# A change to a kernel

A Trainium2 kernel in Tile. Each change is traced through the code before it is run; then its result is given, and at the end why.

## The inputs

From the reference program:

~~~python
kernel_name = 'mk_adj_preln_d4_adj_64_060e91'
~~~

The reference program's inputs, by name, type and shape:

~~~text
x: float32 [4096, 64]
adj: float32 [4096, 4096]
L0_gnn_W: float32 [64, 64]
L0_gnn_b: float32 [64]
L0_gnn_scale: float32 []
L0_gnn_Wq: float32 [64, 64]
L0_gnn_bq: float32 [64]
L0_gnn_scale_q: float32 []
L0_gnn_Wk: float32 [64, 64]
L0_gnn_bk: float32 [64]
L0_gnn_scale_k: float32 []
L0_gnn_att_bias: float32 []
L0_gnn_att_scale: float32 []
L1_gnn_weight: float32 [64, 64]
L1_gnn_bias: float32 [64]
L2_gnn_t: float32 [1]
L3_gnn_W: float32 [64, 128]
~~~

## The kernel

This version passes the check below. Parts that the changes do not touch are left out, as marked.

~~~python
import random
from collections import deque
from contextlib import ExitStack
from types import SimpleNamespace
import concourse.bass as bass
import concourse.tile as tile
from concourse import mybir
from concourse.masks import make_identity
from concourse._compat import with_exitstack
F32 = mybir.dt.float32
BF16 = mybir.dt.bfloat16
FP8 = mybir.dt.float8e4
# ... lines 13 to 18 left out
I32 = mybir.dt.int32
PSUM = bass.MemoryType.PSUM
N = 4096
D = 64
P = 128
NT = N // P
IB = 512
NIB = N // IB
CI = IB // P
CG = 2
NG = NT // CG
QUAD = P // NT
EPS = 1e-5
MAX_NEIGH = 100
LANES = 2
KEPT = P - LANES
# ... lines 35 to 49 left out
):
    nc = tc.nc
    cpool = ctx.enter_context(tc.tile_pool(name="const", bufs=1))
    vec = cpool.tile([P, NV], F32, name="vec")
# ... lines 54 to 56 left out
    w_sb = cpool.tile([P, NW], F32, name="w_sb")
    wxn_sb = cpool.tile([P, 2, D], F32, name="wxn_sb")
# ... lines 59 to 61 left out
    def more_in():
        for s in range(2):
            half = slice(s * D, (s + 1) * D)
            nc.sync.dma_start(out=wxn_sb[half, 0, :], in_=wts[:, W_X : W_X + D])
            nc.sync.dma_start(out=wxn_sb[half, 1, :], in_=wnb[0:D, 0:D])
    one = cpool.tile([P, 1], F32, name="one")
    nc.vector.memset(one, 1.0)
    eps = cpool.tile([P, 1], F32, name="eps")
    nc.vector.memset(eps, EPS)
    eps_up = cpool.tile([P, 1], F32, name="eps_up")
    nc.vector.memset(eps_up, EPS / UP / UP)
    ident = cpool.tile([P, P], F32, name="ident")
    make_identity(nc, ident)
    fold = cpool.tile([P, D], F32, name="fold")
    nc.vector.tensor_tensor(fold, ident[:, 0:D], ident[:, D:P], ALU.add)
    after = cpool.tile([P, P], BF16, name="after")
# ... lines 78 to 83 stand in the diff
    nc.scalar.activation(exp_s, scal[:, 0:3], AF.Exp)
    tried = cpool.tile([P, 1], F32, name="tried")
    nc.scalar.activation(tried, exp_s[:, 0:1], AF.Sqrt)
    att_a = cpool.tile([P, 1], F32, name="att_a")
    att_c = cpool.tile([P, 1], F32, name="att_c")
    nc.vector.reciprocal(att_a, scal[:, 4:5])
    nc.vector.tensor_scalar(att_a, att_a, 2.0, None, ALU.mult)
    nc.vector.tensor_tensor(att_c, att_a, scal[:, 3:4], ALU.add)
    UNIT = 2.0 ** (127 - MAX_NEIGH)
    level = cpool.tile([P, 2], F32, name="level")
    for n, unit in enumerate((UNIT, 1.0)):
        nc.vector.memset(level[0:D, n : n + 1], unit * STEP / UP)
        nc.vector.memset(level[D:P, n : n + 1], unit / UP)
    turn_v = cpool.tile([P, 1], F32, name="turn_v")
    odd = cpool.tile([P, NIB * NT], F32, name="odd")
# ... lines 99 to 103 left out
    def model(general):
        sfx = "_g" if general else ""
        stack = ExitStack()
        def pool(name, bufs, on=stack, **kw):
            return on.enter_context(tc.tile_pool(name=name + sfx, bufs=bufs, **kw))
        HR = 8
# ... lines 110 to 113 left out
        def rows_in(gr):
            r0, n = ROWS[gr]
            for r in range(r0, r0 + n, HR):
                rows = slice(r, r + HR)
                nc.sync.dma_start(out=x_sb[:, rows, :], in_=x[:, rows, :])
        rows_in(0)
        order0 = tuple(reversed(range(NIB)))
# ... lines 121 to 123 left out
        ]
        masks = {}
        def get_mask(mp, ib):
            masks[ib] = mp.tile([P, NT, IB], FP8, name=f"mask{ib}{sfx}")
        loaded = [0]
        def load_masks(n):
            while n and not general and loaded[0] < len(todo) and todo[loaded[0]][0] in masks:
                ib, g = todo[loaded[0]]
                nc.gpsimd.dma_start(out=masks[ib][:, g * CG : (g + 1) * CG, :], in_=adjt[ib, g])
                loaded[0] += 1
                n -= 1
        EARLY = 4
        CHECKED = 3
# ... lines 137 to 142 stand in the diff
        mp0 = pool("mask_a", 1, side="right")
        for ib in order0[:EARLY]:
            get_mask(mp0, ib)
        l0 = ExitStack()
        ck = None if general else pool("ck", 1, l0)
        kpool = pool("kpool", 1, l0)
        fb = kpool.tile([P, NT, D], F32, name="fb" + sfx)
        kt = kpool.tile([P, NT // 2, P], F32, name="kt" + sfx)
        def rows_tile(name, tag, on=epi, bufs=1, dtype=F32):
            return on.tile([P, CI, D], dtype, tag=name, name=f"{name}{tag}{sfx}", bufs=bufs)
# ... lines 153 to 159 stand in the diff
            elif vector:
                nc.vector.tensor_scalar(asb, acc, scale, None, ALU.mult)
            elif isinstance(scale, float):
                nc.scalar.activation(asb, acc, AF.Copy, scale=scale)
            else:
                nc.scalar.activation(asb, acc, AF.Identity, scale=scale)
            return asb
        def turned(asb, b, tag, adding=False):
            shape = (P, CI, D if adding else P)
            if b is None:
                pt = pm.tile(list(shape), F32, tag="pr", name=f"pt{tag}{sfx}")
            else:
                pt = bank(b, f"pt{tag}", shape)
            for c in range(CI):
                part = asb[:, c * P : (c + 1) * P]
                if adding:
                    nc.tensor.matmul(pt[:, c, :], part, fold, start=True, stop=True)
                else:
                    nc.tensor.transpose(pt[:, c, :], part, ident)
            return pt
        def halves_added(to, asb, pt):
            v = asb.rearrange("p (c i) -> p c i", c=CI)
            nc.scalar.copy(v, pt)
            yield
            nc.gpsimd.tensor_tensor(to, v[:, :, 0:D], v[:, :, D:P], ALU.add)
            yield
        def split(h, s2, rows, steps=2):
# ... lines 187 to 192 left out
        def rsqrt(v, tag, on=epi, n=CI, key=""):
            y, a = (small(f"rs_{a}{key}", tag, on, n) for a in "ya")
            nc.vector.tensor_scalar(
                y.bitcast(I32), v.bitcast(I32), -0.5, 1597463007.0, ALU.mult, ALU.add
# ... lines 197 to 203 left out
        def norm(rows, h, tag, table, up=UP):
# ... lines 205 to 238 left out
        def step():
            for job in list(jobs):
                if job[0] is not None and next(job[0], jobs) is jobs:
# ... lines 242 to 247 left out
        ready = {}
        def need(layer, t):
            while t // CI not in ready.setdefault(layer, set()):
                assert jobs
                step()
        def drain():
            while jobs:
                step()
        def block(ib):
            return slice(ib * CI, (ib + 1) * CI)
        def load(stream, ib, g, name):
            at = stream.tile([P, CG, IB], F32, tag="at", name=f"{name}_{ib}_{g}{sfx}")
            nc.sync.dma_start(out=at, in_=adjt[ib, g])
# ... lines 261 to 266 stand in the diff
            k = checks.popleft()
            ib, t = divmod(k, NT)
            if tiles == 2 and k % 2 == 0:
                checks.popleft()
                at = more[0].tile([P, CG, IB], F32, tag="ckw", name=f"ckw_{k}", bufs=more[1])
                nc.sync.dma_start(out=at, in_=adjt[ib, t // CG])
            else:
                at = ck.tile([P, IB], F32, tag="ck", name=f"ck_{k}", bufs=CHECKED)
                nc.sync.dma_start(out=at, in_=adjt[ib, t // CG][:, t % CG, :])
            nc.vector.scalar_tensor_tensor(
                at, at, 0.0, at, ALU.not_equal, ALU.not_equal, accum_out=odd[:, k : k + 1]
            )
# ... lines 279 to 284 left out
        if not general:
# ... lines 286 to 288 left out
        if not general:
# ... lines 290 to 293 left out
        def bias_rows():
# ... lines 295 to 302 left out
            for n in range(3):
                nc.gpsimd.tensor_copy(high, v if n == 0 else left)
                to = total if n == 0 else part
                nc.gpsimd.tensor_scalar(to, high, sel[:, n : n + 1], None, ALU.mult)
# ... lines 307 to 311 left out
        class Listing:
            HOP, TURN, TRIALS = 0.15, 0.12, 2500
            def __init__(self):
                self.parts = []
            def add(self, engine, us, emit, *after, takes=(), frees=None, at=0.0, form=None):
                part = SimpleNamespace(
                    engine=engine, us=us, emit=emit, after=after, takes=takes, frees=frees, at=at,
                    form=form, n=len(self.parts), then=[], place=None,
                )
                for q in after:
                    q.then.append(part)
                self.parts.append(part)
                return part
            def plan(self, names, lead):
                busy, forms, places = {}, {}, dict.fromkeys(names, 0.0)
                at = [part.at for part in self.parts]
                open_ = [len(part.after) for part in self.parts]
                able = [part for part in self.parts if not part.after]
                where, order, last = {}, [], 0.0
                while able:
                    best = None
                    for part in able:
# ... lines 334 to 336 left out
                        t, place = max(at[part.n], free_at), None
# ... lines 338 to 357 left out
                    for q in part.then:
                        at[q.n] = max(at[q.n], end + self.HOP)
# ... lines 360 to 362 left out
                assert len(order) == len(self.parts)
                return last, order, where
            def run(self, names, fill):
                draw = random.Random(1)
                lead = [0.0] * len(self.parts)
# ... lines 368 to 380 left out
        def root(y, a, tag):
            z, q = (small(f"n{b}{tag}", "", pro, a.shape[1]) for b in "zq")
            nc.vector.tensor_scalar(
                z.bitcast(I32), a.bitcast(I32), 0.5, GUESS, ALU.mult, ALU.add
            )
            for share, to in ((SHARE, z), (0.25, y)):
                nc.vector.reciprocal(q, z)
                nc.vector.scalar_tensor_tensor(q, q, share, a, ALU.mult, ALU.mult)
                nc.vector.tensor_tensor(to, q, z, ALU.add)
        tables, flats = [], []
        TURN = ("pm", "pa")
        def turn_tile(part, name, shape=(P, CI, P)):
            on, tag = (pm, "pr") if part.place == "pm" else (pa0, "pa")
            return on.tile(list(shape), F32, tag=tag, name=name + sfx)
        def before0(todo, gr, bias):
# ... lines 396 to 400 left out
            def add(engine, us, emit, *after, **kw):
                return todo.add(engine, us, emit, *after, **kw)
            def rows(u):
                return slice(r0 + u * HR, r0 + (u + 1) * HR)
            def of(u, n=1):
                return slice(u * HR * n, (u + 1) * HR * n)
            def buffer(tag, name, shape):
                return pro.tile(shape, F32, tag=f"{tag}{gr}", name=f"{name}{gr}{sfx}")
            def numbers(name, n=1):
                return small(f"{name}{gr}", "", pro, R * n)
            def begin(_):
                v.st, v.va = numbers("st"), numbers("va")
# ... lines 413 to 425 left out
            def squared(to, frm, part):
                return lambda _: nc.scalar.activation(
                    getattr(v, to)[:, part, :], getattr(v, frm)[:, part, :], AF.Square
# ... lines 429 to 433 left out
            def rooted(_):
                v.rs = numbers("rs")
# ... lines 436 to 443 left out
            at = (6.6, 14.5)[gr]
            last = None
            for u in HALF:
                last = add("DVE", 0.68, mean(u), *([last] if last else []), at=at + 0.9 * u)
# ... lines 448 to 455 left out
            def turned_half(frm, u, name):
                def emit(part):
                    frm_rows = frm(u)
                    pt = turn_tile(part, f"pt_{name}{gr}_{u}", (P, HR // 2, P))
                    for k in range(HR // 2):
                        nc.tensor.transpose(
                            pt[:, k, :],
                            frm_rows[:, 2 * k : 2 * k + 2, :].rearrange("p c d -> p (c d)"), ident,
                        )
                    setattr(v, f"pt{name}{u}", pt)
                return emit
            def laid(to, u, name):
                def emit(_):
                    if to is None:
                        into = kt[:, r0 // 2 : (r0 + R) // 2, :]
                    else:
                        if not hasattr(v, to):
                            setattr(v, to, buffer("B", to, [P, K, P]))
                        into = getattr(v, to)
                    nc.scalar.copy(into[:, u * HK : (u + 1) * HK, :], getattr(v, f"pt{name}{u}"))
                return emit
            def across(frm, name, needs, to, waits=()):
                done = []
                for u in HALF:
                    t = add("PE", 0.7, turned_half(frm, u, name), *needs[u], takes=TURN)
                    done.append(add("ACT", 0.6, laid(to, u, name), t, *waits, frees=t))
                return done
            ht = across(lambda u: v.xc[:, of(u), :], "h", [[x] for x in xn], "ht")
            def product(frm, pairs, n, first, start, name):
                w = n * D
                sets = K if n == 1 else HK
                def emit(_):
                    if start:
                        v.ps = ppro.tile([P, CG, IB], F32, tag="ps", name=f"ps_{name}{gr}{sfx}")
                        for s in range(2):
                            half = slice(s * D, (s + 1) * D)
                            nc.tensor.matmul(
                                v.ps[:, s, 0 : sets * w].rearrange("p (k d) -> p k d", d=w), ones[half, :],
                                brow[half, first : first + w].unsqueeze(1).to_broadcast([D, sets, w]),
                                start=True, stop=False, skip_group_check=True,
                            )
                    for k, pair in pairs:
                        for s in range(2):
                            half = slice(s * D, (s + 1) * D)
                            nc.tensor.matmul(
                                v.ps[:, s, k * w : (k + 1) * w], getattr(v, frm)[half, pair, :],
                                w_sb[half, first : first + w],
                                start=False, stop=True, skip_group_check=True,
# ... lines 504 to 514 left out
            def h_out(u):
                def emit(_):
                    if not hasattr(v, "t"):
                        v.t = buffer("A", "t", [P, 2, K, D])
                    k = slice(u * HK, (u + 1) * HK)
                    nc.scalar.copy(
# ... lines 521 to 527 left out
            def times(name, frm, n):
                def emit(_):
                    sg = numbers(f"sg{name}", n)
# ... lines 531 to 533 left out
            def squares(name, frm, buf, n, j):
                def emit(_):
                    if j == 0:
                        setattr(v, f"sq{name}", buffer(buf, f"sq{name}", [P, R * n, D]))
                    part = slice(j * HR, (j + 1) * HR)
# ... lines 539 to 543 left out
            def time_sums(name, n, scales):
                def emit(_):
                    tm, t2 = numbers(f"tm{name}", n), numbers(f"t2{name}", n)
# ... lines 547 to 556 left out
            def norms(name, n, j):
                def emit(_):
                    if j == 0:
                        setattr(v, f"rr{name}", numbers(f"rr{name}", n))
                    part = slice(j * HR, (j + 1) * HR)
# ... lines 562 to 598 left out
            def h_rows(u):
                def emit(_):
                    k = slice(u * HK, (u + 1) * HK)
# ... lines 602 to 607 left out
            def h_times(u):
                def emit(_):
                    k = slice(u * HK, (u + 1) * HK)
                    nc.scalar.copy(
# ... lines 612 to 619 left out
            def q_out(u):
                def emit(_):
                    if u == 0:
                        v.tq = buffer("C", "tq", [P, len(HALF), 2, 2 * HK, D])
                    nc.scalar.copy(v.tq[:, u].rearrange("p s k d -> p s (k d)"), v.ps)
# ... lines 625 to 635 left out
            def qk_rows(u, j, engine):
                def emit(_):
                    if j == 1 and u == 0:
                        v.kr = buffer("A", "kr", [P, R, D])
                    part = slice(u * 2 * HR, (u + 1) * 2 * HR)
                    r3 = v.rrq[:, part].rearrange("p (s k j) -> p s k j", s=2, j=2)[:, :, :, j]
                    to = v.kr[:, of(u), :] if j else q_sb[:, rows(u), :]
                    engine.tensor_tensor(
                        by_half(to),
# ... lines 645 to 648 left out
            def qk_times(u, j):
                def emit(_):
                    part = slice(u * 2 * HR, (u + 1) * 2 * HR)
                    to = v.kr[:, of(u), :] if j else q_sb[:, rows(u), :]
                    nc.scalar.mul(
                        to[:, :, 0].rearrange("p (k s) -> p s k", s=2),
# ... lines 655 to 670 left out
        def count_constants():
            tmp = epi.tile([P, 2, P], F32, tag="sup", name="tri")
            tri, diag = tmp[:, 0, :], tmp[:, 1, :]
            nc.gpsimd.memset(tri, 1.0)
            nc.gpsimd.affine_select(
                out=tri,
                in_=tri,
                compare_op=ALU.is_gt,
                fill=0.0,
                base=0,
                pattern=[[-1, P]],
                channel_multiplier=1,
            )
            nc.gpsimd.memset(part, 0.0)
# ... lines 685 to 710 stand in the diff
        stream0 = pool("stream0", 1, l0) if general else None
        spare, turn = [], [0]
        edge = [False]
        qts = {}
        def queries_turned(ib, pt):
            for k in range(CI // 2):
                c = ib * CI + 2 * k
                nc.tensor.transpose(
                    pt[:, k, :], q_sb[:, c : c + 2, :].rearrange("p c d -> p (c d)"), ident
                )
        def queries_laid(ib, pt):
            qt = work.tile([P, IB], F32, tag="qt", name=f"qt_{ib}{sfx}", bufs=2)
            to = qt.rearrange("p (k c i) -> p k c i", k=CI // 2, c=2)
            for c in range(2):
                for s in range(2):
                    nc.scalar.copy(
                        to[s * D : (s + 1) * D, :, c, :], pt[c * D : (c + 1) * D, 0 : CI // 2, :]
                    )
            qts[ib] = qt
        def queries(ib):
# ... lines 731 to 734 left out
            pt = pm.tile([P, CI, P], F32, tag="pr", name=f"pq_{ib}{sfx}")
            queries_turned(ib, pt)
            yield
            queries_laid(ib, pt)
        def rows0(ib, asb):
# ... lines 740 to 744 left out
            pt = turned(asb, None, tag)
            yield
            sup = rows_tile("sup", tag)
            yield from halves_added(sup, asb, pt)
# ... lines 749 to 769 left out
        def scores(ib, g):
            turn[0] = (turn[0] + 1) % 3
            on = spare[0] if spare and turn[0] == 0 else pp
            ps = on.tile([P, CG, IB], F32, tag="pp", name=f"ps_{ib}_{g}{sfx}")
            for c in range(CG):
                half = slice(c * D, (c + 1) * D)
# ... lines 776 to 779 left out
        def att_tile(ib, g):
            return work.tile(
                [P, CG, IB], F32, tag="att", name=f"att_{ib}_{g}{sfx}", bufs=ATTS
            )
        def sigmoids(ps, to=None):
            to = ps if to is None else to
            nc.scalar.activation(to, ps, AF.Sigmoid, bias=att_c, scale=att_a)
            return to
        def masked(ib, g, frm, att):
            mask = masks[ib][:, g * CG : (g + 1) * CG, :]
            if general:
                at = load(stream0, ib, g, "at0")
                nc.vector.tensor_tensor(att, frm, at, ALU.mult)
                nc.vector.tensor_scalar(mask, at, 0.0, None, ALU.not_equal, saturate=False)
            else:
                nc.vector.tensor_tensor(att, frm, mask, ALU.mult)
        def gather(acc, lhs, g, rhs, at):
            for c in range(CG):
                t = g * CG + c
                nc.tensor.matmul(
                    acc[c * D : (c + 1) * D, :], lhs[:, t, :], rhs[:, c, :],
                    start=(at == 0), stop=(at == NG - 1), skip_group_check=True,
                )
        def first_rows_and_block():
            listing = Listing()
            add = listing.add
            bias = add("POOL", 8.1, lambda _: bias_rows(), at=6.5)
            for n in range(0 if general else len(todo) * EARLY // NIB * 5 // 8):
                add("POOL", 0.56, lambda _: load_masks(1), at=2.2 * max(n - 5, 0))
            made = [before0(listing, gr, bias) for gr in range(len(ROWS))]
            table = add("ACT", 1.5, lambda _: nc.scalar.activation(tried, tried, AF.Sigmoid), *tables)
            for part in flats:
                part.after += (table,)
                table.then.append(part)
            v = SimpleNamespace(att=[], pt={}, acc=None, at=0)
            asked = {}
            last = NIB - 1
            def turn_q(ib):
                def emit(part):
                    v.pt[ib] = turn_tile(part, f"pq_{ib}")
                    queries_turned(ib, v.pt[ib])
                return emit
            for ib in (last, last - 1):
# ... lines 823 to 826 left out
                asked[ib] = add(
                    "ACT", 1.5, lambda _, ib=ib: queries_laid(ib, v.pt[ib]), q, frees=q
                )
            def make_room(_):
                v.acc = pa0.tile([P, IB], F32, tag="pa", name=f"acc0_{last}{sfx}")
# ... lines 832 to 834 left out
            for n, (ib, g) in enumerate(todo[: NG + 2]):
                gr = next(i for i, (r0, m) in enumerate(ROWS) if r0 <= g * CG < r0 + m)
# ... lines 837 to 848 left out
                def emit_gather(_, tile=tile):
                    gather(v.acc, fb, tile.g, tile.att, v.at)
                    v.at += 1
# ... lines 852 to 865 left out
            v.idle = pp.tile([P, CG, IB], F32, tag="pp", name="idle" + sfx)
            v.filling = 0
            def fill(part):
# ... lines 869 to 873 left out
                for _ in range(int((part.idle - 0.1) / 0.215) if v.filling else 50):
                    v.filling += 1
                    nc.tensor.matmul(
                        v.idle[:, v.filling % CG, :], ones,
                        ones.unsqueeze(1).to_broadcast([P, IB // P, P]),
                        start=True, stop=True, skip_group_check=True,
                    )
                v.filling = max(v.filling, 1)
            listing.run(("pm", "pa", "ps", "pp0", "pp1", *slots), fill)
            return v.acc, v.att
        with tc.manual_schedule():
            acc, late = first_rows_and_block()
            push(rows0(order0[0], evacuated(order0[0], acc, 0)), 10)
            pro_stack.close()
            mp1 = pool("mask_b", 1, side="right")
            for ib in order0[EARLY:]:
                get_mask(mp1, ib)
            spare.append(pool("pp1", 1, l0, space=PSUM))
            if not general:
                push(count_constants(), 1)
            asking = iter(())
            def on():
                step()
                next(asking, None)
            sizes = [2] * 8 if general else [4] * 4
# ... lines 899 to 904 stand in the diff
                    edge[0] = n == size - 1
                    ps = scores(ib, g)
                    if size > 2 and not now:
                        att = frm = sigmoids(ps, att_tile(ib, g))
                    else:
                        frm, att = sigmoids(ps), att_tile(ib, g)
                    masked(ib, g, frm, att)
# ... lines 912 to 917 stand in the diff
                for ib, g, att in late:
                    at = done % NG
                    if at == 0:
                        acc = pa0.tile([P, IB], F32, tag="pa", name=f"acc0_{ib}{sfx}")
                        if ib > 0:
                            asking = queries(ib - 1)
                    gather(acc, fb, g, att, at)
                    if at == NG - 1:
                        push(rows0(ib, evacuated(ib, acc, 0)), 10)
                    done += 1
                late = now
            edge[0] = True
            if len(checks) % 2:
                check()
            if general:
                drain()
        l0.close()
        s2b = None
        parts_b = pool("parts_b", 1)
        fa = parts_b.tile([P, NT, D], F32, name="fa" + sfx)
        if not general:
# ... lines 939 to 945 stand in the diff
        banks = pool("banks", 1, space=PSUM)
        def bank(b, name, shape=(P, IB)):
            return banks.tile(list(shape), F32, tag=f"bank{b}", name=name + sfx)
        COUNTS = (0, 1, 2, 5, 6)
        SUMS = (2, 5, 6, 0, 1)
        sums_begun = [0]
        def next_sum(layer, ib):
            sums_begun[0] += 1
            return bank(SUMS[(sums_begun[0] - 1) % len(SUMS)], f"acc{layer}_{ib}")
        def flagged(flag):
            steps = 7
            while checks:
                check(2)
# ... lines 959 to 964 left out
            pf = pm.tile([P, CI], F32, tag="pr", name="pf")
# ... lines 966 to 968 left out
        def rows1(ib, asb):
# ... lines 970 to 973 left out
            pt = pm.tile([P, CI, D], F32, tag="pr", name=f"pr{tag}{sfx}")
            for c in range(CI):
                nc.tensor.matmul(
                    pt[:, c, :], asb[:, c * P : (c + 1) * P], w_sb[:, W_1 : W_1 + D],
                    start=True, stop=True,
                )
            yield
            nc.vector.tensor_tensor(xr, xr, pt, ALU.add)
            yield
            h = fa[:, rows, :]
            yield from norm(rows, h, tag, True)
            if not general:
                yield from split(h, s2b, rows)
# ... lines 987 to 1006 stand in the diff
            nc.vector.scalar_tensor_tensor(size, wn, -1.0, wn, ALU.mult, ALU.max)
            yield
            pw = bank(COUNTS[-1], "pw", (P, D))
            nc.tensor.matmul(
                pw, one[0:D, :].to_broadcast([D, P]), size[0:D, :], start=True, stop=True
            )
            yield
            bound, steps, turn = (small(f"wn_{a}", "", work1, 1) for a in ("b", "s", "t"))
            nc.vector.tensor_reduce(bound, pw, AX.X, ALU.max)
            nc.vector.tensor_scalar(bound, bound, 8.0, 2.0**-100, ALU.mult, ALU.max)
            EXP = 2.0**23
            nc.vector.tensor_scalar(
                steps.bitcast(I32), bound.bitcast(I32), 1.0 / EXP, 0.0, ALU.mult, ALU.add
            )
            nc.vector.tensor_scalar(
                turn.bitcast(I32), steps.bitcast(I32), -EXP, 278.0 * EXP, ALU.mult, ALU.add
            )
            nc.vector.tensor_scalar(
                turn_v.bitcast(I32), steps.bitcast(I32), EXP, -EXP, ALU.mult, ALU.add
            )
            nc.vector.tensor_scalar(wn, wn, turn, None, ALU.mult)
        def degrees_of(quad):
            pd = pm.tile([P, CI, QUAD], F32, tag="pr", name=f"pd_{quad}")
            for c in range(CI):
                nc.tensor.matmul(
                    pd[:, c, :], many[quad][:, c * P : (c + 1) * P], part,
                    start=True, stop=True,
                )
            yield
            rows = slice(quad * QUAD * CI, (quad + 1) * QUAD * CI)
            to = rdegs[:, rows].rearrange("p (s c) -> p s c", s=QUAD)
            nc.vector.tensor_scalar(to, pd.rearrange("p c s -> p s c"), 1.0, None, ALU.max)
            nc.vector.reciprocal(rdegs[:, rows], rdegs[:, rows])
            nc.vector.tensor_scalar(rdegs[:, rows], rdegs[:, rows], turn_v, None, ALU.mult)
        def both(s2, t):
            return s2[:, t, :, :].rearrange("p k d -> p (k d)")
# ... lines 1043 to 1081 stand in the diff
                    out=apart_s[n * NT : (n + 1) * NT, :],
                    in_=s2a[KEPT + n : KEPT + n + 1, :, :, :].rearrange("p t k d -> p t (k d)"),
                )
        def counted(units):
            cnts = []
# ... lines 1087 to 1095 stand in the diff
            for s, (cnt, (ib, t)) in enumerate(zip(cnts, units)):
                w = work1.tile([P, IB], I16, tag=f"w{s}", name=f"w_{ib}_{t}{sfx}", bufs=2)
                if s == 1 or (s == 3 and k % 4 == 1):
                    nc.vector.tensor_scalar(w, cnt, 0.0, None, ALU.max)
                else:
                    nc.scalar.activation(w, cnt, AF.Relu)
                ws.append(w.bitcast(BF16))
            return ws
        with tc.manual_schedule():
            accs = {}
            def products(units, ws):
                for (ib, t), w in zip(units, ws):
                    if t == NT - 1:
                        accs[ib] = bank(3 + ib % 2, f"acc1_{ib}")
                    need(1, max(t, 0))
                    nc.tensor.matmul(
                        accs[ib], apart_s if t < 0 else both(s2a, t), w,
                        start=(t == NT - 1), stop=False, skip_group_check=True,
                    )
                    if t < 0:
# ... lines 1116 to 1143 stand in the diff
            late, k, moved = None, 0, False
            for blocks in GROUPS:
                units = [(ib, t) for t in reversed(range(-1, NT)) for ib in blocks]
                for at in range(0, len(units), CI):
                    now = units[at : at + CI]
                    cnts = counted(now)
                    ws = weights(now, cnts, k)
                    if late is not None:
                        products(*late)
                    late = now, ws
                    if k % 2 and k >= 4:
# ... lines 1155 to 1161 stand in the diff
                assert moved
                if not general:
                    push(giving(blocks), 2)
            products(*late)
        l1.close()
        l2 = ExitStack()
        epi2 = pool("epi2", 1, l2)
        stream2 = own_sb = v_sb3 = None
        if general:
            stream2 = pool("stream2", 2, l2)
            own_sb = epi2.tile([P, NT, D], F32, name="own" + sfx)
            v_sb3 = epi2.tile([P, NT, D], F32, name="v3" + sfx)
        SKEW = 4
        made, beats, often = [0], [0], [True, False]
        def beat():
            step()
            beats[0] += 1
            if beats[0] == NIB * NT // 4 + 24:
                often[:] = [True, True, False]
            if often[beats[0] % len(often)]:
                check(2)
        def product(acc, ib, t, s2, layer):
            need(layer, t)
            nc.tensor.matmul(
                acc, both(s2, t), masks[ib][:, t, :],
                start=(t == 0), stop=(t == NT - 1), skip_group_check=True,
# ... lines 1188 to 1191 left out
        def products23(acc, ib, ts, s2, rows32, layer):
            if general:
                for g in range(NG):
                    gather(acc, rows32, g, load(stream2, ib, g, f"at{layer}"), g)
            for t in () if general else ts:
                product(acc, ib, t, s2, layer)
        def sums(layer, s2, rows32, done, lead, split):
            begun = {}
            for n in range(0 if general else split + SKEW * (lead - 1)):
                for ib in range(lead):
                    t = n - SKEW * ib
                    if t == 0:
                        begun[ib] = next_sum(layer, ib)
                    if 0 <= t < split:
                        product(begun[ib], ib, t, s2, layer)
            for ib in range(NIB):
                if ib in begun:
                    acc = begun[ib]
                    products23(acc, ib, list(range(split, NT)), s2, rows32, layer)
                else:
                    acc = next_sum(layer, ib)
                    products23(acc, ib, list(range(NT)), s2, rows32, layer)
                done(ib, acc)
                if general:
                    drain()
        sums_level = 1.0 / UP if general else level[:, 1:2]
        def rows2(ib, acc):
# ... lines 1219 to 1221 left out
            asb = evacuated(ib, acc, 2, sums_level, third=ib % 3 == 2)
            yield
            yield
            pt = turned(asb, None, tag)
            yield
            prod = rows_tile("prod", tag, epi2)
            yield from halves_added(prod, asb, pt)
# ... lines 1229 to 1239 left out
            pt = bank(4, f"ph{tag}", (P, CI, P))
            for c in range(CI // 2):
                nc.tensor.transpose(
                    pt[:, c, :], h3[:, 2 * c : 2 * c + 2, :].rearrange("p c d -> p (c d)"), ident
# ... lines 1244 to 1246 left out
            nc.scalar.copy(ht, pt[:, 0 : CI // 2, :])
            yield
            pn = [bank(3 + s, f"pn{tag}_{s}", (P, 2 * CI, D)) for s in range(2)]
            for c in range(CI):
                s, k = c % 2, c // 2
                half = slice(s * D, (s + 1) * D)
                nc.tensor.matmul(
                    pn[s][:, 2 * k : 2 * k + 2, :].rearrange("p s d -> p (s d)"), ht[half, k, :],
# ... lines 1255 to 1257 left out
            own = (own_sb if general else fa)[:, rows, :]
            v = v_sb3[:, rows, :] if general else rows_tile("v", tag, epi2)
            for s in range(2):
                nc.scalar.copy(own[:, s::2, :], pn[s][:, 0 : CI : 2, :])
                nc.scalar.copy(v[:, s::2, :], pn[s][:, 1 : CI : 2, :])
            yield
            if not general:
                yield from split(v, s2a, rows)
                ready.setdefault(3, set()).add(ib)
        def rows3(ib, acc):
            tag = f"3_{ib}"
            rows = block(ib)
            late = ib == NIB - 2
            asb = evacuated(ib, acc, 3, sums_level, third=ib % 3 == 2)
# ... lines 1272 to 1274 left out
            pt = turned(asb, 3 + ib % 2, tag)
            yield
            y = rows_tile("y", tag, epi2, 2)
            yield from halves_added(y, asb, pt)
            nc.vector.tensor_tensor(y, y, bc(rdegs[:, rows], CI), ALU.mult)
            if not late:
                yield
            own = (own_sb if general else fa)[:, rows, :]
            (nc.vector if late else nc.gpsimd).tensor_tensor(y, y, own, ALU.add)
            if not late:
                yield
            nc.vector.scalar_tensor_tensor(y, y, 0.0, x_sb[:, rows, :], ALU.max, ALU.add)
            (nc.scalar if late else nc.gpsimd).dma_start(out=out[:, rows, :], in_=y)
        def last_rows3(ib, acc):
            own = own_sb if general else fa
# ... lines 1290 to 1296 stand in the diff
                nc.scalar.activation(asbs[0][:, half], acc[:, half], AF.Copy, scale=sums_level)
            else:
                nc.scalar.activation(asbs[0][:, half], acc[:, half], AF.Identity, scale=sums_level)
            nc.vector.tensor_scalar(
                asbs[1][:, half], acc[:, H * P :], sums_level, None, ALU.mult
            )
            if not general:
                any_odd.append(nc.values_load(flag[0:1, 0:1], min_val=0, max_val=1))
            yield
            y = rows_tile("y", f"3_{ib}", epi2, 2)
            for u in range(2):
                rows = slice(ib * CI + u * H, ib * CI + (u + 1) * H)
                pt = bank(3 + u, f"pt3_{ib}_{u}", (P, H, D))
                for c in range(H):
                    nc.tensor.matmul(
                        pt[:, c, :], asbs[u][:, c * P : (c + 1) * P], fold, start=True, stop=True
                    )
                for c in range(H):
                    t = ib * CI + u * H + c
                    nc.vector.scalar_tensor_tensor(
                        y[:, u * H + c, :], pt[:, c, :], rdegs[:, t : t + 1], own[:, t, :],
# ... lines 1318 to 1322 left out
        def degrees(ib):
            pd = bank(3, f"pdg_{ib}", (P, CI))
            for g in range(NG):
                at = load(stream2, ib, g, "atd")
                for c in range(CI):
                    for d in range(CG):
                        nc.tensor.matmul(
                            pd[:, c : c + 1], at[:, d, c * P : (c + 1) * P], one,
                            start=(g == 0 and c == 0 and d == 0), stop=(g == NG - 1 and d == CG - 1),
                            skip_group_check=True,
                        )
            to = rdegs[:, block(ib)]
            nc.vector.tensor_scalar(to, pd, 1.0, None, ALU.max)
            nc.vector.reciprocal(to, to)
            nc.vector.tensor_scalar(to, to, turn_v, None, ALU.mult)
        flag, any_odd = None, []
        with tc.manual_schedule():
            def done2(ib, acc):
                push(rows2(ib, acc), 6)
            def done3(ib, acc):
                nonlocal flag
                push(last_rows3(ib, acc) if ib == NIB - 1 else rows3(ib, acc), 4)
                if ib == NIB - 3 and not general:
                    flag = cpool.tile([1, 1], I32, name="flag")
                    push(flagged(flag), 1)
            sums(2, s2b, fa, done2, 4, 24)
            if general:
                for ib in range(NIB):
# ... lines 1351 to 1364 left out
):
# ... lines 1366 to 1378 left out
    arrays = {
        "x_dram": arr(x).reshape(NT, P, D).transpose(1, 0, 2),
        "adjt_dram": arr(adj).reshape(NIB, IB, NG, CG, P).transpose(0, 2, 4, 3, 1),
# ... lines 1382 to 1403 left out
~~~

## The check

Each version is built for the chip and then run in the instruction-level simulator with its race detector on. The run must end, and the outputs must be finite and agree with the reference within bounds. A version can fail by a data race, a semaphore race, a deadlock, NaN or inf, wrong values, a read of memory that it has not written, or a refusal by the build. The simulator fills memory that was never written with NaN and refuses most reads of bytes that still belong to an earlier tile. Tile gives a tile its slot at its first write; tiles of one tag take their slots in the order in which the code first writes them, while other ready work may be reordered; a deadlock over slots is found when the kernel is built.

## Change 1, to the kernel above

~~~diff
--- before.py
+++ after.py
@@ -78,6 +78,7 @@
     beyond = cpool.tile([P, P], BF16, name="beyond")
     pair = cpool.tile([P, NT], BF16, name="pair")
     apart = cpool.tile([P, P], BF16, name="apart")
+    later = cpool.tile([P, P], BF16, name="later")
     lane = cpool.tile([P, 2 * NT - 1], BF16, name="lane")
     part = cpool.tile([P, QUAD], BF16, name="part")
     exp_s = cpool.tile([P, 3], F32, name="exp_s")
@@ -137,6 +138,11 @@
         ATTS = 2 if general else 6
         parts = pool("parts", 1)
         s2a = parts.tile([P, NT, 2, D], FP16, name="s2a" + sfx)
+        apart_m = {0: parts.tile([P, QUAD, IB], FP8, name="apart_m0" + sfx)}
+        if not general:
+            nc.gpsimd.memset(apart_m[0][LANES * NT : P, :, :].bitcast(I32), 0)
+        else:
+            nc.vector.memset(apart_m[0][LANES * NT : P, :, :].bitcast(I32), 0)
         q_sb = s2a.rearrange("p t k d -> p t (k d)").bitcast(F32)
         epi = pool("epi", 1)
         pm = pool("pm", 1, space=PSUM)
@@ -153,7 +159,7 @@
         def small(name, tag, on=epi, n=CI):
             return on.tile([P, n], F32, tag=name, name=f"{name}{tag}{sfx}")
         def evacuated(ib, acc, layer, scale=None, vector=False, third=False):
-            on, bufs = (evac, 1) if third else (epi, 2)
+            on, bufs = (epi, 1) if third or layer == 0 else (evac, 2)
             asb = on.tile([P, IB], F32, tag="asb", name=f"asb{layer}_{ib}{sfx}", bufs=bufs)
             if scale is None:
                 nc.scalar.copy(asb, acc)
@@ -261,6 +267,13 @@
             return at
         checks = deque(() if general else range(NIB * NT))
         more = []
+        def lane_of(ib, n):
+            return masks[ib][KEPT + n : KEPT + n + 1, :, :]
+        def apart_rows(ib, n):
+            return apart_m[ib // QUAD][n * NT : (n + 1) * NT, ib % QUAD, :]
+        def taken(ib):
+            for n in range(LANES):
+                nc.sync.dma_start(out=apart_rows(ib, n), in_=lane_of(ib, n))
         def check(tiles=1):
             if not checks:
                 return
@@ -685,26 +698,28 @@
             nc.gpsimd.memset(beyond, 0.0)
             nc.gpsimd.memset(pair, 0.0)
             nc.gpsimd.memset(apart, 0.0)
-            own = float((MAX_NEIGH + 1) * 128)
-            for r in range(QUAD):
-                at = slice(r * NT, (r + 1) * NT)
+            nc.gpsimd.memset(later, 0.0)
+            own = float(MAX_NEIGH * 128)
+            for n in range(LANES):
+                at = slice(n * NT, (n + 1) * NT)
                 eye = ident[at, at]
-                if r < LANES:
-                    nc.gpsimd.tensor_scalar(apart[at, at], eye, own, None, ALU.mult)
-                    nc.gpsimd.tensor_scalar(pair[at, :], eye, 1.0, None, ALU.mult)
-                    if r == 0:
-                        nc.gpsimd.tensor_scalar(apart[at, NT : 2 * NT], eye, 128.0, None, ALU.mult)
-                else:
-                    for c in range(LANES):
-                        to = slice(c * NT, (c + 1) * NT)
-                        nc.gpsimd.tensor_scalar(apart[at, to], eye, -128.0, None, ALU.mult)
+                nc.gpsimd.tensor_scalar(pair[at, :], eye, 1.0, None, ALU.mult)
+                nc.gpsimd.tensor_scalar(apart[at, at], eye, own, None, ALU.mult)
+                if n > 0:
+                    nc.gpsimd.tensor_scalar(apart[at, 0:NT], eye, -128.0, None, ALU.mult)
                 yield
+            yield
+            yield
             nc.vector.tensor_scalar(diag, ident, float(MAX_NEIGH * 128), None, ALU.mult)
             nc.vector.scalar_tensor_tensor(after, tri, -128.0, diag, ALU.mult, ALU.add)
             nc.vector.memset(after[:, KEPT:P], 0.0)
             for q in range(QUAD):
                 lanes = slice(q * NT, (q + 1) * NT)
                 nc.gpsimd.tensor_scalar(beyond[lanes, lanes], tri[lanes, lanes], 1.0, None, ALU.mult)
+                for n in range(LANES):
+                    nc.gpsimd.tensor_scalar(
+                        later[lanes, n * NT : (n + 1) * NT], tri[lanes, lanes], -128.0, None, ALU.mult
+                    )
                 nc.vector.memset(part[lanes, q : q + 1], 1.0)
             nc.vector.memset(lane, 0.0)
             nc.vector.memset(lane[:, NT - 1 : NT], 1.0)
@@ -899,6 +914,7 @@
             first = [2] * 7 if general else [4, 4, 3, 3]
             sizes = first + (NIB - 2) * sizes + [0]
             k, done = NG + 2, NG
+            LEAVING = {100: 3, 104: 2, 108: 1, 112: 0}
             for size in sizes:
                 now = []
                 for n, (ib, g) in enumerate(todo[k : k + size]):
@@ -912,6 +928,8 @@
                     now.append((ib, g, att))
                     load_masks(1)
                     k += 1
+                    if not general and k in LEAVING:
+                        taken(LEAVING[k])
                     if k > 2 * NG and k % 8 in (0, 2, 4, 5, 7):
                         check()
                     on()
@@ -939,7 +957,7 @@
             s2b = parts_b.tile([P, NT, 2, D], FP16, name="s2b")
             more[:] = pool("ck2", 1), 4
         evac = pool("evac", 1)
-        apart_m = parts_b.tile([P, NIB, IB], FP8, name="apart_m" + sfx)
+        apart_m[1] = parts_b.tile([P, QUAD, IB], FP8, name="apart_m1" + sfx)
         apart_s = parts_b.tile([P, 2 * D], FP16, name="apart_s" + sfx)
         l1 = ExitStack()
         work1 = pool("work1", 1, l1)
@@ -987,20 +1005,20 @@
                 ready.setdefault(2, set()).add(ib)
             nc.vector.scalar_tensor_tensor(xr, h, -0.1 / UP, xr, ALU.mult, ALU.add)
         def chunks_counted(quad, meanwhile):
-            many = bank(3 + quad, f"many{quad}")
+            pc = bank(3 + quad, f"many{quad}")
             for t in range(NT):
                 for q in range(QUAD):
                     nc.tensor.matmul(
-                        many[q * NT : (q + 1) * NT, :], lane[:, NT - 1 - t : 2 * NT - 1 - t],
+                        pc[q * NT : (q + 1) * NT, :], lane[:, NT - 1 - t : 2 * NT - 1 - t],
                         masks[quad * QUAD + q][:, t, :],
                         start=(t == 0), stop=(t == NT - 1), skip_group_check=True,
                     )
+                if t in meanwhile:
+                    meanwhile[t]()
                 if t % 8 == 0:
-                    if quad == 0 or t < NT // 2:
-                        check(2)
                     step()
-                    next(meanwhile, None)
-            return many
+            many[quad] = work1.tile([P, IB], BF16, name=f"many{quad}{sfx}")
+            nc.scalar.copy(many[quad], pc)
         def weights_scaled():
             wn = wxn_sb[:, 1, :]
             size = work1.tile([P, D], F32, name="wn_size")
@@ -1043,39 +1061,34 @@
         GROUPS = ((0, 1), (2, 3), (4, 5), (6, 7))
         MOST = 120.0
         many, turns = {}, [0]
-        def lanes_of(ib, n):
-            return masks[ib][KEPT + n : KEPT + n + 1, :, :]
-        def taken(ib):
-            for n in range(LANES):
-                nc.sync.dma_start(out=apart_m[n * NT : (n + 1) * NT, ib, :], in_=lanes_of(ib, n))
         def given_back(ib):
             for n in range(LANES):
-                nc.sync.dma_start(out=lanes_of(ib, n), in_=apart_m[n * NT : (n + 1) * NT, ib, :])
+                nc.sync.dma_start(out=lane_of(ib, n), in_=apart_rows(ib, n))
         def numbered(quad):
-            pn = pm.tile([P, IB], F32, tag="pr", name=f"pn_{quad}{sfx}")
+            pn = bank(COUNTS[turns[0] % len(COUNTS)], f"pn_{quad}")
+            turns[0] += 1
             nc.tensor.matmul(
                 pn, beyond, many[quad], start=True, stop=False, skip_group_check=True
             )
             for q in range(QUAD):
                 nc.tensor.matmul(
-                    pn[q * NT : (q + 1) * NT, :], pair, apart_m[:, quad * QUAD + q, :],
+                    pn[q * NT : (q + 1) * NT, :], pair, apart_m[quad][:, q, :],
                     start=False, stop=q == QUAD - 1, skip_group_check=True,
                 )
-            yield
-            two = work1.tile([P, LANES, IB], FP8, name=f"two_{quad}{sfx}")
+            two = work1.tile([P, LANES, IB], FP8, tag="two", name=f"two_{quad}{sfx}")
             nc.vector.tensor_scalar(two[:, 0, :], pn, MOST, None, ALU.min, saturate=False)
             nc.vector.scalar_tensor_tensor(
                 two[:, 1, :], pn, MOST, two[:, 0, :], ALU.min, ALU.subtract,
                 saturate=False,
             )
-            yield
             for q in range(QUAD):
-                ib = quad * QUAD + q
                 rows = slice(q * NT, (q + 1) * NT)
                 for n in range(LANES):
-                    nc.sync.dma_start(out=lanes_of(ib, n), in_=two[rows, n, :])
-                    to = slice((LANES + n) * NT, (LANES + n + 1) * NT)
-                    nc.sync.dma_start(out=apart_m[to, ib, :], in_=two[rows, n, :])
+                    queue = nc.scalar if n and quad == 0 and q < 2 else nc.sync
+                    queue.dma_start(
+                        out=lane_of(quad * QUAD + q, n).bitcast(F32),
+                        in_=two[rows, n, :].bitcast(F32),
+                    )
         def features_apart():
             for n in range(LANES):
                 nc.sync.dma_start(
@@ -1087,9 +1100,18 @@
             for ib, t in units:
                 cnt = bank(COUNTS[turns[0] % len(COUNTS)], f"cnt_{ib}_{t}")
                 turns[0] += 1
-                by, what = (apart, apart_m[:, ib, :]) if t < 0 else (after, masks[ib][:, t, :])
+                by, what = after, masks[ib][:, max(t, 0), :]
+                if t < 0:
+                    by, what = apart, apart_m[ib // QUAD][:, ib % QUAD, :]
                 nc.tensor.matmul(cnt, by, what, start=True, stop=True, skip_group_check=True)
                 cnts.append(cnt)
+            for cnt, (ib, t) in zip(cnts, units):
+                if t < 0:
+                    lanes = slice(ib % QUAD * NT, (ib % QUAD + 1) * NT)
+                    nc.tensor.matmul(
+                        cnt, later[lanes, :], many[ib // QUAD][lanes, :],
+                        start=False, stop=True, skip_group_check=True,
+                    )
             return cnts
         def weights(units, cnts, k):
             ws = []
@@ -1116,28 +1138,28 @@
                         push(rows1(ib, evacuated(ib, accs[ib], 1, level[:, 0:1], False, ib % 2)), 5)
                         if general:
                             drain()
-            def laid(quad, pt):
-                many[quad] = work1.tile([P, IB], BF16, name=f"many{quad}{sfx}")
-                nc.scalar.copy(many[quad], pt)
             def giving(blocks):
                 for ib in blocks:
                     yield
                     given_back(ib)
-            nc.gpsimd.memset(apart_m[LANES * NT : P, :, :].bitcast(I32), 0)
             nc.gpsimd.memset(apart_s[LANES * NT : P, :], 0.0)
-            for ib in range(NIB):
-                taken(ib)
-            if not general:
+            nc.gpsimd.memset(apart_m[1][LANES * NT : P, :, :].bitcast(I32), 0)
+            def all_taken(blocks):
+                for ib in blocks:
+                    taken(ib)
+            if general:
+                all_taken(range(QUAD))
+            else:
                 for _ in weights_scaled():
                     pass
-            laid(0, chunks_counted(0, iter(())))
-            numbers = numbered(0)
-            laid(1, chunks_counted(1, numbers))
-            for _ in numbers:
-                pass
-            numbers = numbered(1)
+            wide = lambda: check(2)
+            chunks_counted(0, {
+                0: wide, 8: wide, 16: lambda: all_taken(range(QUAD, NIB)), 24: wide,
+            })
+            chunks_counted(1, {4: lambda: numbered(0), 16: wide, 24: wide})
             if general:
                 drain()
+                numbered(1)
             else:
                 for quad in range(NIB // QUAD):
                     push(degrees_of(quad), 3)
@@ -1155,7 +1177,8 @@
                         check(2)
                     k += 1
                     step()
-                    next(numbers, None)
+                    if k == 4 and not general:
+                        numbered(1)
                     if not moved and len(ready.get(1, ())) == NIB:
                         features_apart()
                         moved = True
@@ -1290,7 +1313,7 @@
             H = CI // 2
             asbs = [
                 on.tile([P, IB], F32, tag="asb", name=f"asb3_{ib}_{u}{sfx}", bufs=bufs)
-                for u, (on, bufs) in enumerate(((epi, 2), (evac, 1)))
+                for u, (on, bufs) in enumerate(((epi, 1), (evac, 2)))
             ]
             half = slice(0, H * P)
             if general:
~~~

### Trace

1. The hunks, in order.
- A new constant `later` [128,128] BF16, 256 B per partition.
- `apart_m[0]` [128,4,512] FP8 (2048 B) goes into `parts`, with partitions 64:128 memset.
- `evacuated` swaps its pools: layer 0 and `third` use `epi` with 1 buffer, the rest use `evac` with 2.
- `lane_of`, `apart_rows` and `taken` are defined early.
- `apart` is rebuilt and `later` filled in `count_constants`.
- `LEAVING` issues `taken(3..0)` at k = 100, 104, 108, 112.
- `apart_m[1]` (2048 B) replaces the 4096 B tile in `parts_b`.
- `chunks_counted` takes a dict of callbacks and stores `many[quad]` itself.
- `numbered` becomes a plain function. It uses a `COUNTS` bank, tag "two", F32-bitcast DMAs and two DMAs on the ACT queue.
- `counted` gets a second matmul for t < 0.
- The driver of layer 1 is reordered, and `last_rows3` swaps its buffer counts.

2. Are the masks of blocks 3..0 fully loaded in program order before `taken`? `todo` has 128 entries in the order 7..0, so blocks 3, 2, 1 and 0 end at entries 80, 96, 112 and 128. The opening listing issues 128*4//8*5//8 = 40 loads. The loop starts at k = 18 and calls `load_masks(1)` before each `k += 1`, so the count at k is at least min(128, k+22). That gives 122, 126, 128 and 128 at the four points, against 80, 96, 112 and 128. `mp1` exists before the loop, so no load is skipped for want of a mask. The sizes sum to 14 + 6*16 = 110, so k runs 18..128 and meets all four keys. The DMAs read whole written lanes.

3. Shapes: `lane_of` is [1,32,512] and `apart_rows` is [32,512], 16384 bytes each, the same pair as before. `ib//QUAD` and `ib%QUAD` index a [P,4,512] tile. Partitions 0:64 come from two lanes of 32; 64:128 come from the memset. All 128 rows read by `pair` or `apart` are therefore written. `apart_m[1]` is memset, and filled by `all_taken(range(4, 8))` at t = 16 of the first count, before `numbered(1)`. In the general case `all_taken(range(QUAD))` fills quad 0 first, and `numbered(1)` runs after the drain.

4. Does the arithmetic for the lane rows hold? Formerly lane 0 gave 101*128*m0 - 128*(b+m0+m1), that is 128*(100*m0 - b - m1). The new `apart` has 12800 on both diagonals and -128 from rows 32:64 to columns 0:32, giving 12800*m0 - 128*m1. `later` subtracts 128*b. For lane 1 the old form was 101*128*m1 - 128*(b+m0+m1) + 128*m0 = 128*(100*m1 - b), and the new form gives the same. `tri[p,j]` is 1 for p > j, as in `beyond`, so b covers the same chunks. Columns 64:128 of `later` are zero from the memset. `many` holds integers up to 128, exact in BF16.

5. The second matmul: `later[lanes, :]` and `many[...][lanes, :]` both start at partition 0, 32, 64 or 96 with K = 32, all of which the Trainium skill (TensorE: Matmul & The Clock Gate) lists as tile rows. Output starts at partition 0, in the bank of `cnt`. The first matmul there has `start=True`, so its bits are set over every column and quadrant, and `start=False` adds.

6. Can two row tiles write one bank together? The Trainium skill (PSUM — Partial Sum Buffer) warns of writes from different row tiles into one bank. Each group has 66 units, so the last chunk is (ib0,-1),(ib1,-1): full, full, 32-row, 32-row. Each bank gets one full-array matmul and one 32-row matmul. The full one occupies the rows which the small one needs. The two small ones go to different banks. Within a group, no pair of distinct row tiles of one mode meets in a bank.

7. Slots in `numbered`. Quad 0 takes turn 0, bank 0; its readers are two DVE operations emitted at once. Then 16 counts take turns 1..16, and `numbered(1)` at k == 4 takes turn 17, bank 2. The previous tile there was turn 12, whose `weights` read was emitted before. Tag "two" with one buffer: all readers of the first tile are emitted before the second write. No wait points at later code. `numbered(1)` comes long before the group (4,5). Both `yield`s are gone, so the direct calls do execute.

8. Lane overwrite order: `numbered(0)` runs at t = 4 of the second count. Quad 0 was copied to `apart_m[0]` in layer 0 and counted by then, and the second count reads masks 4..7 only. `given_back` restores the lanes from `apart_m`. The generated waits cover the DMA read and the DMA write of the same lanes, including the ACT-queue ones.

9. Could the F32 bitcast show NaN? A NaN or inf pattern needs a top byte of 0x7F or 0xFF. Values of at most 120 and small residuals, possibly negative, never encode as that. 512 bytes divide by 4; the row offsets are aligned.

10. `evacuated` with one buffer in layer 0: the new asb is written at `push`, so it is enough that the previous asb has had all readers emitted. Pushes stand 18 steps apart the first time and 16 afterwards. The readers end at the POOL add inside `halves_added`, a few yields after the start of `rows0`. The meaning of the 10 in `push` and the first lines of `rows0` are left out. Even a start delayed by ten steps leaves the add near step 14. It fits, though this margin is not fully printed.

11. Layers 1 to 3: `third` formerly had one buffer in `evac` and the others two in `epi`; the pools are swapped with equal counts, and `last_rows3` follows (epi 1, evac 2). `evac` is bound before layer 1 and never touched in layer 0.

12. `count_constants` shares tag "sup" with `rows0`, so its timing matters. The old loop had four yields; the new one has two plus two. `tri` is still last read in the same segment, with `later` beside `beyond`. The slot timing is unchanged.

13. Space: in layer 0 +2048, -2048 (asb) and +256. Afterwards -2048 +2048 for apart_m, -2048 +2048 for asb, +256, and "two" saves 1024 in `work1`. Growth is 256 B; the total cannot be formed.

14. Checks: five wide checks instead of six while counting. `flagged` empties the rest with `while checks`, and parity stays even. In the general case `check` returns at once.

15. No fault is found. The riskiest new access is the single asb buffer in layer 0, closed by the 16 steps between pushes; next is the early `taken`, closed by the k+22 load count. The forecast is a pass, with some doubt over the unseen `rows0` and `push` lines and the 256 B.

Verdict before the run: it passes the check (chance of passing: 75 in 100).

### Result

The version passed the check.

## Why change 1 passed

A near version deadlocked:

~~~text
DeadlockException: Deadlock detected!
Tile pn_1_3016 (needed by I-3017, InstMatmult from kernel.py::1069) is waiting for a slot of tag 'pr' of pool 'pm' (bufs=1); all of that tag's slots are held by pd_1_3011.
If the tiles on a line above must be live at the same time, raise bufs= for their tag or give some of them another tag.
  line 1419, in kernel: with tile.TileContext(nc) as tc:
~~~

From that version to this one:

~~~diff
--- before.py
+++ after.py
@@ -1066,5 +1066,6 @@
                 nc.sync.dma_start(out=lane_of(ib, n), in_=apart_rows(ib, n))
         def numbered(quad):
-            pn = pm.tile([P, IB], F32, tag="pr", name=f"pn_{quad}{sfx}")
+            pn = bank(COUNTS[turns[0] % len(COUNTS)], f"pn_{quad}")
+            turns[0] += 1
             nc.tensor.matmul(
                 pn, beyond, many[quad], start=True, stop=False, skip_group_check=True
@@ -1083,8 +1084,10 @@
             for q in range(QUAD):
                 rows = slice(q * NT, (q + 1) * NT)
-                nc.sync.dma_start(
-                    out=masks[quad * QUAD + q][KEPT:P, :, :],
-                    in_=two[rows, :, :].rearrange("t n i -> n t i"),
-                )
+                for n in range(LANES):
+                    queue = nc.scalar if n and quad == 0 and q < 2 else nc.sync
+                    queue.dma_start(
+                        out=lane_of(quad * QUAD + q, n).bitcast(F32),
+                        in_=two[rows, n, :].bitcast(F32),
+                    )
         def features_apart():
             for n in range(LANES):
~~~

The easiest place to break was `numbered(1)`. It is no longer a generator and is called directly at `k == 4`, while jobs pushed earlier may be half emitted.

In the near version it took `pn_1` from `pm` under tag `pr`, with `bufs=1`. `push(degrees_of(quad), 3)` had already let `pd_1` take that slot. `degrees_of` writes `pd` and then stops at a `yield`; `nc.vector.tensor_scalar(to, pd.rearrange(...), ...)`, which frees the slot, comes only in a later `step()`. The matmul on `pn_1` thus waited for a reader standing behind it in code order. The message names this pair: `pn_1_3016` waits, `pd_1_3011` holds the slot.

Here `pn = bank(COUNTS[turns[0] % len(COUNTS)], f"pn_{quad}")` keeps `pn` out of `pr`. On the non-general path quad 0 takes turn 0, four chunks of four counts take turns 1 to 16, and quad 1 takes turn 17, bank 2. That bank's last tile, turn 12, was already read by `weights`, and both readers of `pn` are emitted inside the same call.

The deciding rule, from the message and Tile's slot order: under `tc.manual_schedule()`, with one buffer in the tag, a new tile needs the old holder's last reader emitted earlier than the work on that reader's engine that waits for the new tile.

On a chip. No chip run of this version is shown, and a pass in the simulator leaves that open.

The trace in hindsight. The forecast was right. Step 7 decided it: turns 0, 17 and 12 and bank 2 recount correctly.

Step 10 is false in "16 afterwards" for the non-general path. Pushes fall after 18, 34, 50, 66, 82, 98 and 110 steps, so the last gap is 12. On the general path they fall after 16, 32, 48, 64, 80, 96 and 110 steps, so neither the first 18 nor the last 16 holds there; the last gap is 14. Its "It fits" does not follow either: an add near step 14 would lie beyond a gap of 12. Step 15 repeats "the 16 steps between pushes".

Step 4 is false in "Formerly lane 0 gave 101*128*m0 - 128*(b+m0+m1)". The subtracted sum was capped by `MOST` at 120. Above the cap both forms are negative and become zero. Step 8 is false for the general path in "copied to `apart_m[0]` in layer 0": there `all_taken(range(QUAD))` makes the copy at the start of the layer 1 driver, still before `numbered(0)`.

Step 10 rested on the left-out lines of `push` and `rows0`. The pass settles its asb slot and the space left after 256 B more.

To carry over. When a generator becomes a direct call between jobs that are still pending, list every tile its tags share with those jobs, and check that the slot holder's last reader is emitted before the call. For a single-buffer tag, count the last gap between writes as well as the usual one.
